# A change to a kernel

A Trainium2 kernel in raw Bass. Each change is traced through the code before it is run; then its result is given, and at the end why.

## The inputs

From the reference program:

~~~python
kernel_name = 'mk_decoder_postln_d1_seqx_r8_197fe4'
~~~

The reference program's inputs, by name, type and shape:

~~~text
x: float32 [16, 56, 256]
ctx_1024: float32 [16, 1500, 128]
L0_attn_Wq: float32 [16, 256, 16]
L0_attn_bq: float32 [16, 16]
L0_attn_Wk: float32 [16, 256, 16]
L0_attn_bk: float32 [16, 16]
L0_attn_Wv: float32 [16, 256, 16]
L0_attn_bv: float32 [16, 16]
L0_attn_Wo: float32 [256, 256]
L0_attn_bo: float32 [256]
L0_xattn_Wq: float32 [256, 2048]
L0_xattn_Wk: float32 [128, 2048]
L0_xattn_Wv: float32 [128, 2048]
L0_xattn_Wo: float32 [2048, 256]
L0_xattn_gq: float32 [128]
L0_xattn_gk: float32 [128]
L0_ffn_proj1: float32 [1024, 256]
L0_ffn_proj1_bias: float32 [1024]
L0_ffn_proj2: float32 [256, 1024]
L0_ffn_proj2_bias: float32 [256]
L0_ffn_gate_w: float32 [256, 8]
~~~

## The kernel

This version passes the check below. Parts that the changes do not touch are left out, as marked.

~~~python
import concourse.bass as bass
from concourse import mybir
from contextlib import ExitStack
F32 = mybir.dt.float32
F32R = mybir.dt.float32r
ALU = mybir.AluOpType
ACT = mybir.ActivationFunctionType
AX = mybir.AxisListType
B, T, E = 16, 56, 256
C, SK = 128, 1500
NH, HD = 16, 16
XH, XD = 16, 128
FF = 1024
P = 128
TOK = B * T
NT = TOK // P
EC = E // P
KT = 12
KP = SK // KT
UH = 8
UW = UH * T
# ... lines 22 to 25 left out
def overlay(nc, name, shape, dt=F32):
    with nc.sbuf_tensor(name, shape, dt) as t:
        return t
def rsqrt_refine(dve, link, y, a, t, gain=1.0):
# ... lines 30 to 33 left out
def linker(dve, sem):
    n = [0]
    def link(ins):
        n[0] += 1
        ins.then_inc(sem, 1)
        dve.wait_ge(sem, n[0])
    return link
def self_attention(nc, a, x_nat, xT, x1T_hi, x1T_lo, qo, wk_parts, xq_lo, x1_stored, vo_stored):
    ctx = ExitStack()
    with ctx:
        def sb(name, shape, dt=F32):
            return ctx.enter_context(nc.sbuf_tensor(name, shape, dt))
        def sem(name):
            return ctx.enter_context(nc.semaphore(name))
        PAIRS = B // 2
        NP = 4
# ... lines 50 to 52 left out
        wo = wk
# ... lines 54 to 57 left out
        parity = sb("sa_parity", [P, 2])
# ... lines 59 to 61 left out
        probs = sb("sa_probs", [P, NP, NH, 64])
        pT = sb("sa_pT", [P, 2, NH // 2, P])
        yT = sb("sa_yT", [P, EC, TOK])
# ... lines 65 to 73 left out
        ps = ctx.enter_context(nc.psum_tensor("sa_ps", [P, 8, 512], F32))
        scratch = qo[:, :, :].rearrange("p h t -> p (h t)")
        xwvT = scratch[:, 0:XH * C].rearrange("p (h c) -> p h c", h=XH)
        xwo = scratch[:, XH * C:XH * (C + E)].rearrange("p (h e) -> p h e", h=XH)
        vo = scratch[:, XH * (C + E):XH * (C + 2 * E)]
        xwq = scratch[:, XH * (C + 2 * E):XH * (C + 2 * E) + EC * XH * XD]
        xq_hi = wk_parts[:, :, :].rearrange("p s n -> p (s n)")
        WQ_PART = EC * XH * XD // PAIRS
        qk_loaded, v_loaded, bias_loaded, ident_loaded, x_loaded, o_loaded, xvo_loaded, xwq_loaded = (
# ... lines 83 to 88 stand in the diff
            sem("sa_qT_mm"), sem("sa_kT_mm"), sem("sa_v_mm"), sem("sa_qT_ready"), sem("sa_kT_ready"),
            sem("sa_v_low"), sem("sa_v_high"))
        s_mm, s_masked, max_ready, shifted, exped, sum_ready, normed = (
            sem("sa_s_mm"), sem("sa_s_masked"), sem("sa_max_ready"), sem("sa_shifted"), sem("sa_exped"),
            sem("sa_sum_ready"), sem("sa_normed"))
        pT_mm, pT_ready, y_mm, yT_ready = sem("sa_pT_mm"), sem("sa_pT_ready"), sem("sa_y_mm"), sem("sa_yT_ready")
        vo_mm, vo_ready, xq_hi_ready, xq_lo_ready = (
            sem("sa_vo_mm"), sem("sa_vo_ready"), sem("sa_xq_hi_ready"), sem("sa_xq_lo_ready"))
        o_mm, stat_ready, ln_table, x1_ready, x1T_mm, hi_ready, lo_ready, dve_chain, ln_log, ln_est = (
# ... lines 98 to 100 left out
        GROUPS = (0, 4), (4, NT)
        block = ctx.enter_context(nc.Block())
        @block.sync
        def _(sp):
# ... lines 105 to 111 left out
            sp.dma_start(x_nat[:, :, :], a.x.rearrange("(n p) e -> p n e", p=P)).then_inc(x_loaded, 16)
            sp.dma_start(bo[:, :], a.sa_bo.partition_broadcast(P)).then_inc(x_loaded, 16)
            sp.dma_start(xwvT, a.xv_wT.rearrange("(h d) c -> d h c", d=XD)).then_inc(xvo_loaded, 16)
# ... lines 115 to 124 stand in the diff
            pool.memset(vbd[:, :, :, :], 0.0).then_inc(cleared, 1)
            pool.memset(probs[:, :, :, :], 0.0).then_inc(cleared, 1)
            def shift(p):
                pr = probs[:, p % NP, :, 0:T]
                pool.wait_ge(max_ready, p + 1)
                pool.tensor_tensor(pr, pr, rmax[:, p % NP, :].unsqueeze(2).broadcast_to([P, NH, T]),
                                   ALU.subtract).then_inc(shifted, 1)
            def norm(p):
                pr = probs[:, p % NP, :, 0:T]
# ... lines 134 to 139 left out
            for p in range(PAIRS):
# ... lines 141 to 146 left out
                if p >= 5:
                    for n in ((0, 1, 2), (3, 4), (5, 6))[p - 5]:
                        pool.tensor_tensor(x_nat[:, n, :], x_nat[:, n, :], bo[:, :], ALU.add).then_inc(xb_ready, 1)
        @block.scalar
        def _(act):
# ... lines 152 to 162 left out
            def take_v(m):
# ... lines 164 to 166 left out
                act.activation(vbd[0:T, 4 * m:4 * m + 4, :, 0:HD],
                               ps[0:T, m, :].rearrange("p (b g d) -> p b g d", b=4, d=HD),
                               ACT.Copy).then_inc(v_low, 1)
# ... lines 170 to 173 left out
            def take_pT(p):
# ... lines 175 to 177 left out
                act.activation(pT[:, p % 2, :, :], ps[:, 0:2, :].rearrange("p k (g q) -> p (k g) q", q=P),
                               ACT.Copy).then_inc(pT_ready, 1)
            def take_y(p):
                act.wait_ge(y_mm, p + 1)
                for i in range(EC):
                    act.activation(yT[:, i, 2 * p * T:2 * (p + 1) * T], ps[:, 2 + p % 2, i * 128:i * 128 + 2 * T],
# ... lines 184 to 190 stand in the diff
                act.activation(lnl[:, tiles], lna[:, tiles], ACT.Ln).then_inc(ln_log, 1)
                act.wait_ge(ln_log, g + 1)
                act.activation(lny[:, tiles], lnl[:, tiles], ACT.Exp, scale=-0.5).then_inc(ln_est, 1)
            def x1T_high(n):
                act.wait_ge(x1T_mm, n + 1)
                act.activation(x1T_hi[:, :, n * P:(n + 1) * P],
                               ps[:, n % 2, 0:EC * P].rearrange("p (k t) -> p k t", k=EC),
                               ACT.Copy).then_inc(hi_ready, 1)
# ... lines 199 to 203 left out
            for p in range(PAIRS):
                take_pT(p)
                if p >= 1:
                    take_y(p - 1)
                if p + 3 < PAIRS:
# ... lines 209 to 223 stand in the diff
        def _(dve):
            link = linker(dve, dve_chain)
            dve.memset(pT[:, 0, 0:4, :], 0.0).then_inc(warm_set, 1)
            dve.wait_ge(bias_loaded, 48)
            for m in range(4):
                i, n = divmod(m, 2)
                dve.wait_ge(kT_mm, m + 1)
                for par in range(2):
                    dve.tensor_scalar(kT2[:, i, par, n * UW:(n + 1) * UW], ps[:, 4 + m, 0:UW],
                                      bias[:, 1, i:i + 1], parity[:, par:par + 1],
                                      ALU.add, ALU.mult).then_inc(kT_ready, 1)
# ... lines 235 to 239 left out
            def head_rows(p):
# ... lines 241 to 245 left out
                for i in range(EC):
                    for o in range(2):
# ... lines 248 to 251 left out
                        ).then_inc(s_masked, 1)
                dve.wait_ge(s_masked, 4 * (p + 1))
                dve.tensor_reduce(rmax[:, p % NP, :], probs[:, p % NP, :, 0:T], AX.X, ALU.max).then_inc(max_ready, 1)
            def row_sums(p):
# ... lines 256 to 258 left out
                link(dve.tensor_reduce(rsum[:, p % 2, :], probs[:, p % NP, :, 0:T], AX.X, ALU.add))
                dve.reciprocal(rsum[:, p % 2, :], rsum[:, p % 2, :]).then_inc(sum_ready, 1)
# ... lines 261 to 267 stand in the diff
                tiles = slice(*GROUPS[g])
                dve.wait_ge(stat_ready, tiles.stop)
                dve.tensor_scalar(lna[:, tiles], mv[:, tiles, 1], LN_EPS, None, ALU.add).then_inc(ln_table, 1)
            def normalise(g):
                tiles = slice(*GROUPS[g])
                dve.wait_ge(ln_table, g + 1)
                dve.wait_ge(ln_est, g + 1)
                link(rsqrt_refine(dve, link, lny[:, tiles], lna[:, tiles], lnt[:, tiles]))
                for n in range(*GROUPS[g]):
                    dve.tensor_scalar(z[:, n, :], z[:, n, :], mv[:, n, 0:1], lny[:, n:n + 1],
                                      ALU.subtract, ALU.mult).then_inc(x1_ready, 1)
            def x1T_low(n):
                dve.wait_ge(hi_ready, n + 1)
                dve.tensor_tensor(x1T_lo[:, :, n * P:(n + 1) * P],
                                  ps[:, n % 2, 0:EC * P].rearrange("p (k t) -> p k t", k=EC),
                                  x1T_hi[:, :, n * P:(n + 1) * P].bitcast(F32), ALU.subtract).then_inc(lo_ready, 1)
# ... lines 284 to 288 left out
            for p in range(PAIRS):
                if p + 1 < PAIRS:
                    row_sums(p + 1)
                if p + 3 < PAIRS:
                    head_rows(p + 3)
                if p >= 1:
                    part = slice((p - 1) * WQ_PART, p * WQ_PART)
# ... lines 296 to 315 stand in the diff
            pe.wait_ge(warm_set, 1)
            for _ in range(WARM):
                pe.matmul(ps[:, 0, :], pT[:, 0, 0, :], pT[:, 0, 0:4, :], start=True, stop=True)
            pe.wait_ge(qk_loaded, 64)
            for w, base, done in ((wq, 0, qT_mm), (wk, 4, kT_mm)):
                for m in range(4):
                    i, n = divmod(m, 2)
                    for k in range(EC):
                        mm = pe.matmul(ps[:, base + m, 0:UW], w[:, k, i * P:(i + 1) * P],
                                       xT[:, k, n * UW:(n + 1) * UW], start=(k == 0), stop=(k == EC - 1))
                    mm.then_inc(done, 1)
            def project_v(m):
# ... lines 328 to 330 left out
                for b in range(4 * m, 4 * m + 4):
                    for par in range(2):
                        for k in range(EC):
                            mm = pe.matmul(ps[64 * par:64 * par + T, m, (b % 4) * P:(b % 4 + 1) * P],
# ... lines 335 to 337 left out
                mm.then_inc(v_mm, 1)
            def scores(p):
                if p >= 1:
                    pe.wait_ge(s_masked, 4 * p)
# ... lines 342 to 345 left out
                for e in range(2):
                    b = 2 * p + e
                    for i in range(EC):
                        for r in range(4):
                            rows = slice(32 * r, 32 * r + 32)
                            col = 2 * T * i
                            mm = pe.matmul(ps[64 * e:64 * e + 64, 4 + r, col:col + 2 * T],
                                           qT[rows, i, b * T:b * T + 64], kT2[rows, i, :, b * T:(b + 1) * T],
                                           start=True, stop=True)
                mm.then_inc(s_mm, 1)
            def turn(p):
                pe.wait_ge(normed, p + 1)
                if p >= 1:
                    pe.wait_ge(pT_ready, p)
                else:
                    pe.wait_ge(v_low, 4)
                    pe.wait_ge(v_high, 4)
                    pe.wait_ge(ident_loaded, 16)
                for g in range(NH // 2):
                    mm = pe.transpose(ps[:, g // 4, (g % 4) * P:(g % 4 + 1) * P],
                                      probs[:, p % NP, 2 * g:2 * g + 2, :], ident[:, :])
                mm.then_inc(pT_mm, 1)
            def weigh(p):
                pe.wait_ge(pT_ready, p + 1)
                if p >= 2:
                    pe.wait_ge(yT_ready, 2 * (p - 1))
                for e in range(2):
                    for g in range(NH // 2):
                        r = 32 * (g % 4)
                        mm = pe.matmul(ps[r:r + 32, 2 + p % 2, (g // 4) * P + e * T:(g // 4) * P + (e + 1) * T],
                                       vbd[:, 2 * p + e, g, :], pT[:, p % 2, g, 64 * e:64 * e + T],
                                       start=True, stop=True)
                mm.then_inc(y_mm, 1)
            def project_out(n):
                if n == 0:
# ... lines 381 to 401 stand in the diff
                pe.wait_ge(x1_ready, n + 1)
                if n >= 2:
                    pe.wait_ge(lo_ready, n - 1)
                for k in range(EC):
                    mm = pe.transpose(ps[:, n % 2, k * P:(k + 1) * P], z[:, n, k * P:(k + 1) * P], ident[:, :])
                mm.then_inc(x1T_mm, 1)
            for p in range(3):
                scores(p)
                project_v(p)
            project_v(3)
            for p in range(PAIRS):
                if p + 3 < PAIRS:
                    scores(p + 3)
# ... lines 415 to 434 stand in the diff
               x1_stored, vo_stored):
    ctx = ExitStack()
    with ctx:
        def sb(name, shape, dt=F32):
            return ctx.enter_context(nc.sbuf_tensor(name, shape, dt))
        def sem(name):
            return ctx.enter_context(nc.semaphore(name))
        QH = 4
# ... lines 443 to 455 left out
        ps = ctx.enter_context(nc.psum_tensor("xq_ps", [P, 8, 512], F32))
# ... lines 457 to 463 left out
        V = (XH // QH) * NT
        TURN_LAG, QP_LAG = 2, 3
        @block.sync
        def _(sp):
# ... lines 468 to 470 left out
            sp.dma_start(wk_in, a.xk_w).then_inc(wk_loaded, 16)
            for b in range(2):
# ... lines 473 to 479 stand in the diff
                n, quarter = divmod(v, XH // QH)
                if v >= 4:
                    pe.wait_ge(qn_ready, v - 3)
                out, rows, cols = ps[:, v % 4, :], slice(n * P, (n + 1) * P), slice(quarter * 512, (quarter + 1) * 512)
                for k in range(EC):
                    pe.matmul(out, x1T_hi[:, k, rows], wq_hi[:, k, cols], start=(k == 0), stop=False)
                    pe.matmul(out, x1T_hi[:, k, rows], wq_lo[:, k, cols], start=False, stop=False)
                    mm = pe.matmul(out, x1T_lo[:, k, rows], wq_hi[:, k, cols], start=False, stop=(k == EC - 1))
                mm.then_inc(q_mm, 1)
            def turn(v):
                pe.wait_ge(qn_ready, v + 1)
                if v == 0:
                    pe.wait_ge(rest_loaded, 48)
                if v >= 2:
                    pe.wait_ge(qhT_ready, v - 1)
                for g in range(QH):
                    mm = pe.transpose(ps[:, 4 + v % 2, g * P:(g + 1) * P], qn[:, v % 4, g, :], ident[:, :])
                mm.then_inc(qT_mm, 1)
            def project_to_ctx(v):
# ... lines 499 to 501 left out
                for g in range(QH):
                    mm = pe.matmul(ps[:, 6 + v % 2, g * P:(g + 1) * P], wkT[:, QH * (v % (XH // QH)) + g, :],
                                   qhT[:, v % 2, g, :], start=True, stop=True)
                mm.then_inc(qp_mm, 1)
# ... lines 506 to 513 left out
        def _(act):
            act.wait_ge(gains_ready, 1)
            for v in range(V + TURN_LAG):
                if v < V:
# ... lines 518 to 520 left out
                    act.activation(sq[:, v % 2, :], ps[:, v % 4, :], ACT.Square).then_inc(squared, 1)
                if v >= TURN_LAG:
# ... lines 523 to 526 left out
                    act.activation(qhT[:, w % 2, :, :], ps[:, 4 + w % 2, :].rearrange("p (g t) -> p g t", g=QH),
                                   ACT.Copy, scale=gqk[:, 0:1]).then_inc(qhT_ready, 1)
                if v < V:
# ... lines 530 to 532 left out
                    act.activation(rs[:, v % 2, :], lg[:, v % 2, :], ACT.Exp, scale=-0.5).then_inc(table_ready, 1)
        @block.vector
        def _(dve):
            link = linker(dve, dve_chain)
            dve.wait_ge(rest_loaded, 48)
            dve.tensor_tensor(gqk[:, :], gains[:, 0:1], gains[:, 1:2], ALU.mult).then_inc(gains_ready, 1)
            for v in range(V + QP_LAG):
                i = v % 2
                if v < V:
                    dve.wait_ge(squared, v + 1)
                    link(dve.tensor_reduce(ss[:, i, :], sq[:, i, :].rearrange("p (h d) -> p h d", d=XD), AX.X, ALU.add))
                    dve.tensor_scalar(ss[:, i, :], ss[:, i, :], 1.0 / XD, RMS_EPS, ALU.mult, ALU.add
                                      ).then_inc(mean_ready, 1)
                if v >= QP_LAG:
                    w = v - QP_LAG
# ... lines 548 to 554 stand in the diff
                    dve.wait_ge(table_ready, v + 1)
                    link(rsqrt_refine(dve, link, rs[:, i, :], ss[:, i, :], rt[:, i, :]))
                    if v >= 4:
                        dve.wait_ge(qT_mm, v - 3)
                    dve.tensor_tensor(qn[:, v % 4, :, :], ps[:, v % 4, :].rearrange("p (h d) -> p h d", d=XD),
                                      rs[:, i, :].unsqueeze(2).broadcast_to([P, QH, XD]), ALU.mult
                                      ).then_inc(qn_ready, 1)
class Phase:
    def __init__(self, b=None, pair=None, i=0):
        self.b, self.pair, self.i = b, pair, i
    def shift(self, n):
        return Phase(self.b + n) if self.pair is None else Phase(None, self.pair, self.i + n)
    def at(self, per_phase, const):
        if self.pair is None:
            return per_phase * self.b + const
        return self.pair * (2 * per_phase) + (per_phase * self.i + const)
    def parity(self):
        return (self.i if self.b is None else self.b) % 2
    def within(self, first, last):
        return self.b is None or first <= self.b <= last
# ... lines 575 to 585 left out
def wait(eng, s, value):
    if not isinstance(value, int) or value > 0:
        eng.wait_ge(s, value)
STEPS = 2 * KT
SHIFT_LAG = KT + 2
DEN_LAG = SHIFT_LAG + 1
PV_LAG = SHIFT_LAG + 3
TD = 5
NPR = 6
WH = 6
def pos_s(ph, j):
    h, t = divmod(j, KT)
    if ph.b is not None:
        u = 2 * ph.b + h
        return KT * u + t + (u - 2 + (t > TD) if u >= 2 else 0)
    return ph.at(2 * (KT + 1), (KT + 1) * h + t - 2 + (t > TD))
def pos_d(ph, h):
    if ph.b is not None:
        u = 2 * ph.b + h
        return min(KT * u + TD + 1, STEPS * B) + u - 2
    return ph.at(2 * (KT + 1), (KT + 1) * h + TD - 1)
def bank_s(ph, j):
    h, t = divmod(j, KT)
    return pos_s(ph, j) % 2 if ph.b is not None else (h + t + (t > TD)) % 2
def bank_d(ph, h):
    return pos_d(ph, h) % 2 if ph.b is not None else (h + TD + 1) % 2
def closes(ph, j):
    return j % KT == TD and (ph.b is None or 2 <= 2 * ph.b + j // KT <= 2 * B + 1)
def lagged(ph, j, lag):
    y = j - lag
# ... lines 616 to 621 stand in the diff
    if j == 20:
        return (2, 0) if ph.within(-1, 13) else None
    return (1, j // 4 + 1)
def cross_attention(nc, a, qo, wk_parts, ctxT_in, probs, wk_in, wk_loaded, ctxT_loaded, vo, vo_loaded):
    ctx = ExitStack()
    with ctx:
        def sb(name, shape, dt=F32):
            return ctx.enter_context(nc.sbuf_tensor(name, shape, dt))
        def sem(name):
            return ctx.enter_context(nc.semaphore(name))
# ... lines 632 to 637 left out
        scores = sb("xa_scores", [P, STEPS, UH, T])
# ... lines 639 to 642 left out
        den = sb("xa_den", [KP, 2, UW])
# ... lines 644 to 648 left out
        rk = sb("xa_rk", [KP, 2, KT, XH])
# ... lines 650 to 652 left out
        s_ps = ctx.enter_context(nc.psum_tensor("xa_s_ps", [P, 2, 512], F32))
# ... lines 654 to 662 left out
        mean_ready, ln_ready, table_ready, rk_ready = (
# ... lines 664 to 667 left out
        s_done, s_taken = sem("xa_s_done"), sem("xa_s_taken")
        max_done, gmax_ready = sem("xa_max_done"), sem("xa_gmax_ready")
        shift_done, exp_done, den_done, pv_done = (
# ... lines 671 to 676 stand in the diff
                src = a.ctxT[ph.b] if ph.b is not None else a.ctxT[bass.ds(ph.at(1, 0), 1)].rearrange("o c k -> (o c) k")
                sp.dma_start(ctxT_in[:, ph.parity(), :, :].rearrange("c t p -> c (t p)"), src
                             ).then_inc(ctxT_loaded[ph.parity()], 16)
            def load_nat(ph):
                src = a.ctx[ph.b].rearrange("(p t) c -> p (t c)", t=KT) if ph.b is not None else \
                    a.ctx[bass.ds(ph.at(1, 0), 1)].rearrange("o (p t) c -> (o p) (t c)", t=KT)
                sp.dma_start(ctx_nat[:, ph.parity(), :, :].rearrange("p t c -> p (t c)"), src
                             ).then_inc(nat_loaded[ph.parity()], 16)
            def body(ph):
                if ph.within(-1, 14):
                    wait(sp, pv_done, ph.at(STEPS, 0))
                    load_nat(ph.shift(1))
                if ph.within(-1, 12):
                    wait(sp, hi_ready, ph.at(KT // 2, KT))
                    wait(sp, lo_ready, ph.at(KT // 2, KT))
                    load_ctxT(ph.shift(3))
                if ph.b == B - 1:
                    sp.wait_ge(k_done, STEPS * B)
                    sp.dma_start(vo[:, :, :], a.vo).then_inc(vo_loaded, 16)
            each_phase(sp, body, 12)
        @block.gpsimd
        def _(pool):
# ... lines 699 to 704 left out
            def body(ph):
# ... lines 706 to 708 left out
                for j in range(STEPS):
                    h, t = divmod(j, KT)
                    y = lagged(ph, j, SHIFT_LAG)
                    if y is not None and not vector_shifts(ph):
                        if y % KT == 0:
                            pool.wait_ge(gmax_ready, ph.at(2, y // KT + 1))
                        wait(pool, exp_done, ph.at(STEPS, y - 1))
# ... lines 716 to 734 stand in the diff
                        pool.tensor_tensor(spare[:, :], ones[:, 0:1], ones[:, 1:2], ALU.mult)
                        pool.partition_all_reduce(gmax[:, h, :], cmax[:, h, :], KP, bass_max
                                                  ).then_inc(gmax_ready, 1)
                    if t == 6 and ph.within(0, 15) and not (ph.b == 15 and h == 1):
                        q_low(ph.shift(h), 1 - h)
            each_phase(pool, body, 14)
        @block.scalar
        def _(act):
# ... lines 743 to 745 left out
            def split_high(ph, c):
                i = ph.parity()
                act.wait_ge(ctxT_loaded[i], 16 * (ph.b // 2 + 1) if ph.b is not None else
                            ph.pair * 16 + 16 * (ph.i // 2 + 1))
                if ph.within(2, B):
                    act.wait_ge(s_done, pos_s(ph.shift(-2), KT + 2 * c + 1) + 1)
                act.activation(ctxT_hi[:, i, 2 * c:2 * c + 2, :], ctxT_in[:, i, 2 * c:2 * c + 2, :],
                               ACT.Copy).then_inc(hi_ready, 1)
            def body(ph):
                for j in range(STEPS):
                    h, t = divmod(j, KT)
                    if ph.within(-1, 14):
                        wait(act, k_done, ph.at(STEPS, STEPS + j + 1))
                        wait(act, summed, ph.at(STEPS, STEPS + j - 1))
                        k_cols = k_ps[0:KP, j % 2, :, :].rearrange("p k n -> p (k n)")
                        for g in range(WH, UH):
                            head = UH * (j % 2) + g
                            own = k_cols[:, g * XD:(g + 1) * XD]
# ... lines 764 to 766 left out
                    if split_at(ph, j):
                        ahead, c = split_at(ph, j)
                        split_high(ph.shift(ahead), c)
                    if closes(ph, j):
                        n = ph.at(2, h - 1)
                        act.wait_ge(s_done, pos_d(ph, h) + 1)
                        wait(act, o_taken, ph.at(2, h - 2))
# ... lines 774 to 779 stand in the diff
                        wait(act, pv_done, ph.at(STEPS, y - NPR + 1))
                        wait(act, den_done, ph.at(STEPS, y - NPR + 1))
                        act.activation(probs[0:KP, y % NPR, :], shifted[:, y % 2, :], ACT.Exp).then_inc(exp_done, 1)
                    for step, ahead, g in ((13, 1, slice(0, 6)), (1, 0, slice(6, 12))):
                        if j == step and ph.shift(ahead).within(0, 15):
# ... lines 785 to 790 left out
                    if t == 4 and ph.within(0, 15) and not (ph.b == 15 and h == 1):
                        if h == 1:
                            act.wait_ge(s_done, pos_s(ph, KT - 1) + 1)
                        elif ph.b != 0:
                            act.wait_ge(s_done, pos_s(ph.shift(-1), STEPS - 1) + 1)
# ... lines 796 to 798 left out
            for c in range(4):
                part = slice(c * 512, (c + 1) * 512)
                act.activation(wk_hi[:, part], wk_in[:, part], ACT.Copy).then_inc(wk_hi_ready, 1)
# ... lines 802 to 804 left out
        def _(dve):
            def split_low(ph, c):
                i = ph.parity()
                dve.wait_ge(hi_ready, ph.at(KT // 2, c + 1))
                dve.tensor_tensor(ctxT_lo[:, i, 2 * c:2 * c + 2, :], ctxT_in[:, i, 2 * c:2 * c + 2, :],
                                  ctxT_hi[:, i, 2 * c:2 * c + 2, :].bitcast(F32), ALU.subtract).then_inc(lo_ready, 1)
# ... lines 811 to 817 stand in the diff
                        wait(dve, shift_done, ph.at(STEPS, j - STEPS + 1))
                        dve.tensor_tensor(scores[0:KP, j, :, :],
                                          s_ps[0:KP, bank_s(ph, j), 0:UW].rearrange("p (g q) -> p g q", q=T),
                                          rk[:, ph.parity(), t, UH * h:UH * h + UH].unsqueeze(2)
                                          .broadcast_to([KP, UH, T]), ALU.mult).then_inc(s_taken, 1)
                    if (ph.within(-1, 14) and j >= 1) or (ph.within(0, 15) and j == 0):
                        i = (j - 1) % STEPS
                        dve.wait_ge(squared, ph.at(STEPS, STEPS + j))
                        dve.tensor_reduce(ss[:, i // 2, UH * (i % 2):UH * (i % 2) + WH],
                                          sq[:, i % 2, :].rearrange("p (g d) -> p g d", d=XD), AX.X, ALU.add
                                          ).then_inc(summed, 1)
                    if ph.within(0, 15) and t >= 1:
                        dve.wait_ge(s_taken, pos_s(ph, j) + 1)
                        if t == 1:
                            wait(dve, gmax_ready, ph.at(2, h - 1))
                            dve.tensor_tensor(cmax[:, h, :], score_slot(j), score_slot(j - 1), ALU.max
                                              ).then_inc(max_done, 1)
                        else:
                            wait(dve, max_done, ph.at(2 * (KT - 1), (KT - 1) * h + t - 1))
                            dve.tensor_tensor(cmax[:, h, :], score_slot(j), cmax[:, h, :], ALU.max
                                              ).then_inc(max_done, 1)
                    for step, ahead, g in ((13, 1, slice(0, 6)), (1, 0, slice(6, 12))):
# ... lines 840 to 842 left out
                        if j == step:
                            dve.wait_ge(summed, ph.at(STEPS, STEPS + KT if ahead else STEPS))
                            dve.tensor_scalar(ss[:, g, :], ss[:, g, :], 1.0 / XD, RMS_EPS, ALU.mult, ALU.add
                                              ).then_inc(mean_ready, 1)
                        if j == step + 1:
                            dve.wait_ge(table_ready, ph.at(2, n))
                            count = [0]
                            def link(ins):
                                count[0] += 1
                                ins.then_inc(newton, 1)
                                dve.wait_ge(newton, ph.at(6, 3 * (n - 1) + count[0]))
                            rsqrt_refine(dve, link, rk[:, ph.shift(ahead).parity(), g, :], ss[:, g, :], nt[:, g, :],
                                         XD ** -0.5).then_inc(rk_ready, 1)
                    y = lagged(ph, j, SHIFT_LAG)
                    if y is not None and vector_shifts(ph):
                        if y % KT == 0:
                            dve.wait_ge(gmax_ready, ph.at(2, y // KT + 1))
                        dve.wait_ge(shift_done, ph.at(STEPS, y))
# ... lines 861 to 866 stand in the diff
                                          ).then_inc(s_taken, 1)
                        dve.wait_ge(s_taken, pos_d(ph, h) + 1)
                        dve.scalar_tensor_tensor(rden[:, :], lden[:, :], 2.0, rden[:, :], ALU.subtract, ALU.mult
                                                 ).then_inc(den_step, 1)
                        dve.wait_ge(den_step, ph.at(2, h - 1))
                        dve.wait_ge(pv_done, ph.at(STEPS, KT * (h - 1)))
                        dve.scalar_tensor_tensor(qo[:, UH * h:UH * h + UH, ph.shift(-1).tokens()],
# ... lines 874 to 888 left out
        def _(pe):
# ... lines 890 to 899 left out
            def body(ph):
                for j in range(STEPS):
# ... lines 902 to 925 left out
                    if y is not None:
                        ty, hy, of = y % KT, (y // KT) % 2, ph.shift(y // STEPS)
# ... lines 928 to 937 left out
def output_and_mlp(nc, a, qo, hT_hi, hT_lo, vo, vo_lo, vo_loaded):
    ctx = ExitStack()
    with ctx:
        def sb(name, shape, dt=F32):
            return ctx.enter_context(nc.sbuf_tensor(name, shape, dt))
        def sem(name):
            return ctx.enter_context(nc.semaphore(name))
        FC = FF // P
# ... lines 946 to 970 left out
        ps = ctx.enter_context(nc.psum_tensor("om_ps", [P, 8, 512], F32))
# ... lines 972 to 975 left out
        z_mm, stat_ready, ln_a, ln_l, ln_y, x2_ready, xb_ready = (
            sem("om_z_mm"), sem("om_stat_ready"), sem("om_ln_a"),
            sem("om_ln_l"), sem("om_ln_y"), sem("om_x2_ready"), sem("om_xb_ready"))
        x2T_mm, x2T_hi_ready, x2T_lo_ready, h_mm, h_ready, h_hi_ready, h_lo_ready, y_mm, out_ready, stored, dve_chain = (
            sem("om_x2T_mm"), sem("om_x2T_hi_ready"), sem("om_x2T_lo_ready"), sem("om_h_mm"), sem("om_h_ready"),
# ... lines 981 to 986 stand in the diff
        def _(sp):
            sp.dma_start(x1[:, :, :], a.x1.rearrange("(n p) e -> p n e", p=P)).then_inc(x1_loaded, 16)
# ... lines 989 to 993 left out
            for n in range(NT):
                sp.wait_ge(out_ready, n + 1)
                sp.dma_start(a.out[n * P:(n + 1) * P, :], z[:, n, :]).then_inc(stored, 16)
            sp.wait_ge(stored, 16 * NT)
        @block.gpsimd
        def _(pool):
# ... lines 1000 to 1003 left out
            for n in range(NT):
                pool.wait_ge(x2_ready, n + 1)
                pool.tensor_tensor(xb[:, n, :], z[:, n, :], b2[:, :], ALU.add).then_inc(xb_ready, 1)
        @block.scalar
        def _(act):
            def q_high(n):
                for s in range(2):
# ... lines 1011 to 1015 left out
                    if n == 0:
                        for c in range(4 * s, 4 * s + 4):
                            act.activation(vo_hi[:, 2 * c:2 * c + 2, :], vo[:, 2 * c:2 * c + 2, :],
                                           ACT.Copy).then_inc(vo_hi_ready, 1)
            def table(i, g, count):
                tiles = slice(*GROUPS[i][g])
                act.wait_ge(ln_a, count)
                act.activation(lnl[:, i, tiles], lna[:, i, tiles], ACT.Ln).then_inc(ln_l, 1)
                act.wait_ge(ln_l, count)
                act.activation(lny[:, i, tiles], lnl[:, i, tiles], ACT.Exp, scale=-0.5).then_inc(ln_y, 1)
            def x2T_high(n):
                act.wait_ge(x2T_mm, n + 1)
                act.activation(x2T_hi[:, :, n * P:(n + 1) * P],
                               ps[:, n % 2, 0:EC * P].rearrange("p (k t) -> p k t", k=EC),
                               ACT.Copy).then_inc(x2T_hi_ready, 1)
# ... lines 1031 to 1034 left out
            for w, hi in ((w1, w1_hi), (w2, w2_hi)):
                act.activation(hi[:, :, :], w[:, :, :], ACT.Copy).then_inc(w_hi_ready, 1)
            for n in range(2, NT):
                q_high(n)
            table(0, 0, 1)
            for n in range(0, 4):
                x2T_high(n)
            table(0, 1, 2)
# ... lines 1043 to 1049 stand in the diff
                if m >= NHB:
                    act.wait_ge(h_lo_ready, m - NHB + 1)
                act.activation(h_in[:, m % NHB, :], ps[:, 2 + m % 4, 0:UW], ACT.Gelu,
                               bias=b1[:, f:f + 1]).then_inc(h_ready, 1)
                act.wait_ge(h_ready, m + 1)
                if m == 0:
                    act.wait_ge(z_mm, NT)
                    act.wait_ge(q_lo_ready, 2 * NT)
                act.activation(hT_hi[:, f, n * UW:(n + 1) * UW], h_in[:, m % NHB, :], ACT.Copy
# ... lines 1059 to 1063 left out
        def _(dve):
            link = linker(dve, dve_chain)
# ... lines 1066 to 1077 left out
            def stats(i, n, bank, done, other):
                dve.wait_ge(done, n + 1)
                link(dve.tensor_tensor(z[:, n, :], ps[:, bank, 0:E], other[:, n, :], ALU.add))
                link(dve.bn_stats(stat[:, n, :], z[:, n, :]))
                dve.bn_aggr(mv[:, n, :], stat[:, n, :]).then_inc(stat_ready, 1)
# ... lines 1083 to 1101 left out
            for n in range(NT):
# ... lines 1103 to 1106 left out
                stats(0, n, 4 + n % 4, z_mm, x1)
# ... lines 1108 to 1112 left out
                    for tile in range(0, 4):
                        x2T_low(tile)
            variances(0, 1, 2)
# ... lines 1116 to 1122 stand in the diff
                dve.tensor_tensor(hT_lo[:, f, n * UW:(n + 1) * UW], h_in[:, m % NHB, :],
                                  hT_hi[:, f, n * UW:(n + 1) * UW].bitcast(F32), ALU.subtract).then_inc(h_lo_ready, 1)
            for n in range(NT):
                dve.wait_ge(xb_ready, n + 1)
                stats(1, n, (6, 7, 0, 1)[n % 4], y_mm, xb)
                for g in range(3):
                    if n == GROUPS[1][g][1] - 1:
# ... lines 1130 to 1132 left out
        def _(pe):
# ... lines 1134 to 1137 left out
            def project_out(n):
                if n >= 4:
                    pe.wait_ge(stat_ready, n - 3)
                for h in range(XH):
                    if h % UH == 0:
                        pe.wait_ge(q_hi_ready, 2 * n + h // UH + 1)
                        pe.wait_ge(q_lo_ready, 2 * n + h // UH + 1)
                    if n == 0:
                        pe.wait_ge(vo_lo_ready, h // 2 + 1)
                    m = (2 * n + h // UH) % 4
                    mm = three(ps[:, 4 + n % 4, 0:E], q_hi[:, m, h % UH, :], q_lo[:, m, h % UH, :],
                               vo_hi[:, h, :], vo_lo[:, h, :], h == 0, h == XH - 1)
                mm.then_inc(z_mm, 1)
            def turn(n):
                pe.wait_ge(x2_ready, n + 1)
                if n >= 2:
                    pe.wait_ge(x2T_lo_ready, n - 1)
                for k in range(EC):
                    mm = pe.transpose(ps[:, n % 2, k * P:(k + 1) * P], z[:, n, k * P:(k + 1) * P], ident[:, :])
                mm.then_inc(x2T_mm, 1)
            def up(n):
                pe.wait_ge(x2T_lo_ready, HALF_TILES[n])
                if n == 0:
                    pe.wait_ge(stat_ready, 6)
# ... lines 1162 to 1167 stand in the diff
                        cols = slice(n * UW, (n + 1) * UW)
                        mm = three(ps[:, 2 + m % 4, 0:UW], w1_hi[:, k, f * P:(f + 1) * P],
                                   w1_lo[:, k, f * P:(f + 1) * P], x2T_hi[:, k, cols], x2T_lo[:, k, cols],
                                   k == 0, k == EC - 1)
                    mm.then_inc(h_mm, 1)
            for n in range(NT - 1):
                project_out(n)
            pe.wait_ge(x1_loaded, 32)
            for n in range(4):
# ... lines 1177 to 1184 stand in the diff
                if n >= 4:
                    pe.wait_ge(stat_ready, NT + n - 3)
                rows = slice(n * P, (n + 1) * P)
                for f in range(FC):
                    mm = three(ps[:, (6, 7, 0, 1)[n % 4], 0:E], hT_hi[:, f, rows], hT_lo[:, f, rows],
                               w2_hi[:, f, :], w2_lo[:, f, :], f == 0, f == FC - 1)
                mm.then_inc(y_mm, 1)
class Arrays:
    pass
def program(nc, a):
    with ExitStack() as outer:
        vo_loaded = outer.enter_context(nc.semaphore("vo_loaded"))
        with ExitStack() as ctx:
            qo = ctx.enter_context(nc.sbuf_tensor("qo", [P, XH, TOK], F32))
            vo = overlay(nc, "vo", [P, XH, E])
            wk_parts = ctx.enter_context(nc.sbuf_tensor("wk_parts", [P, 2, XH * XD], F32R))
            ctxT_in = ctx.enter_context(nc.sbuf_tensor("ctxT_in", [P, 2, KT, KP], F32))
            probs = ctx.enter_context(nc.sbuf_tensor("probs", [P, NPR, UW], F32))
# ... lines 1203 to 1206 left out
            vo_stored = ctx.enter_context(nc.semaphore("vo_stored"))
            xT = overlay(nc, "xT", [P, EC, TOK])
            with nc.sbuf_tensor("x1T_lo", [P, EC, TOK], F32R) as x1T_lo, \
                    nc.sbuf_tensor("x1T_hi", [P, EC, TOK], F32R) as x1T_hi, \
                    nc.sbuf_tensor("xq_lo", [P, EC * XH * XD], F32R) as xq_lo, \
                    nc.sbuf_tensor("x_nat", [P, NT, E], F32) as x_nat:
# ... lines 1213 to 1216 left out
        hT_hi = outer.enter_context(nc.sbuf_tensor("hT_hi", [P, FF // P, TOK], F32R))
        hT_lo = outer.enter_context(nc.sbuf_tensor("hT_lo", [P, FF // P, TOK], F32R))
        vo_lo = outer.enter_context(nc.sbuf_tensor("vo_lo", [P, XH, E], F32R))
        output_and_mlp(nc, a, qo, hT_hi, hT_lo, vo, vo_lo, vo_loaded)
def kernel(**inputs):
# ... lines 1222 to 1259 left out
    a.vo = nc.dram_tensor("vo_scratch", (P, XH, E), F32, kind="Internal").ap()
# ... lines 1261 to 1263 left out
~~~

## The check

Each version is built for the chip and then run in the instruction-level simulator with its race detector on. The run must end, and the outputs must be finite and agree with the reference within bounds. A version can fail by a data race, a semaphore race, a deadlock, NaN or inf, wrong values, a read of memory that it has not written, or a refusal by the build. The simulator fills memory that was never written with NaN and refuses most reads of bytes that still belong to an earlier tile.

## Change 1, to the kernel above

~~~diff
--- before.py
+++ after.py
@@ -83,6 +83,8 @@
             sem("sa_qk_loaded"), sem("sa_v_loaded"), sem("sa_bias_loaded"), sem("sa_ident_loaded"),
             sem("sa_x_loaded"), sem("sa_o_loaded"), sem("sa_xvo_loaded"), sem("sa_xwq_loaded"))
         WARM = 3
+        VO_BESIDE = {5: (0, 1), 6: (2, 3), 7: (4,)}
+        OUT_BESIDE = {6: (0, 1), 7: (2, 3)}
         warm_set = sem("sa_warm_set")
         cleared, xb_ready = sem("sa_cleared"), sem("sa_xb_ready")
         qT_mm, kT_mm, v_mm, qT_ready, kT_ready, v_low, v_high = (
@@ -115,10 +117,13 @@
             sp.dma_start(xwo, a.xo_w.rearrange("(h d) e -> d h e", d=XD)).then_inc(xvo_loaded, 16)
             sp.wait_ge(kT_mm, 4)
             sp.dma_start(wo[:, :, :], a.sa_wo.rearrange("(k p) n -> p k n", p=P)).then_inc(o_loaded, 16)
+            sp.wait_ge(vo_ready, XH // 4)
+            half = XH * E // 2
+            sp.dma_start(a.vo.rearrange("p h e -> p (h e)")[:, 0:half], vo[:, 0:half]).then_inc(vo_stored, 16)
             sp.wait_ge(x1_ready, NT)
             sp.dma_start(a.x1.rearrange("(n p) e -> p n e", p=P), z[:, :, :]).then_inc(x1_stored, 16)
             sp.wait_ge(vo_ready, XH // 2)
-            sp.dma_start(a.vo.rearrange("p h e -> p (h e)"), vo).then_inc(vo_stored, 16)
+            sp.dma_start(a.vo.rearrange("p h e -> p (h e)")[:, half:], vo[:, half:]).then_inc(vo_stored, 16)
         @block.gpsimd
         def _(pool):
             pool.memset(qT[:, :, TOK:TOK + 8], 0.0).then_inc(cleared, 1)
@@ -184,7 +189,7 @@
                                    ACT.Identity, bias=bias[:, 2, i:i + 1]).then_inc(yT_ready, 1)
             def take_vo(m):
                 act.wait_ge(vo_mm, m + 1)
-                act.activation(vo[:, m * 2 * E:(m + 1) * 2 * E], ps[:, 2 + m % 2, :], ACT.Copy).then_inc(vo_ready, 1)
+                act.activation(vo[:, m * 2 * E:(m + 1) * 2 * E], ps[:, 6 + m % 2, :], ACT.Copy).then_inc(vo_ready, 1)
             def table(g):
                 tiles = slice(*GROUPS[g])
                 act.wait_ge(ln_table, g + 1)
@@ -209,15 +214,18 @@
                     exp(p + 3)
                 part = slice(p * WQ_PART, (p + 1) * WQ_PART)
                 act.activation(xq_hi[:, part], xwq[:, part], ACT.Copy).then_inc(xq_hi_ready, 1)
+                for m in VO_BESIDE.get(p, ()):
+                    take_vo(m)
+            table(0)
             take_y(PAIRS - 1)
-            table(0)
-            for m in range(4):
-                take_vo(m)
+            take_vo(5)
+            x1T_high(0)
+            x1T_high(1)
+            take_vo(6)
             table(1)
-            for n in range(*GROUPS[0]):
-                x1T_high(n)
-            for m in range(4, XH // 2):
-                take_vo(m)
+            x1T_high(2)
+            x1T_high(3)
+            take_vo(7)
             for n in range(*GROUPS[1]):
                 x1T_high(n)
         @block.vector
@@ -261,7 +269,7 @@
             def stats(n):
                 dve.wait_ge(o_mm, n + 1)
                 dve.wait_ge(xb_ready, n + 1)
-                link(dve.tensor_tensor(z[:, n, :], ps[:, 4 + n % 4, 0:E], z[:, n, :], ALU.add))
+                link(dve.tensor_tensor(z[:, n, :], ps[:, 4 + n % 2, 0:E], z[:, n, :], ALU.add))
                 link(dve.bn_stats(stat[:, n, :], z[:, n, :]))
                 dve.bn_aggr(mv[:, n, :], stat[:, n, :]).then_inc(stat_ready, 1)
             def variances(g):
@@ -296,20 +304,22 @@
                     dve.wait_ge(xq_hi_ready, p)
                     dve.tensor_tensor(xq_lo[:, part], xwq[:, part], xq_hi[:, part].bitcast(F32), ALU.subtract
                                       ).then_inc(xq_lo_ready, 1)
-            for n in range(*GROUPS[0]):
-                stats(n)
+                for n in OUT_BESIDE.get(p, ()):
+                    stats(n)
             variances(0)
             stats(4)
             normalise(0)
             stats(5)
             stats(6)
             variances(1)
+            x1T_low(0)
+            x1T_low(1)
             part = slice((PAIRS - 1) * WQ_PART, PAIRS * WQ_PART)
             dve.wait_ge(xq_hi_ready, PAIRS)
             dve.tensor_tensor(xq_lo[:, part], xwq[:, part], xq_hi[:, part].bitcast(F32), ALU.subtract
                               ).then_inc(xq_lo_ready, 1)
             normalise(1)
-            for n in range(NT):
+            for n in range(2, NT):
                 x1T_low(n)
         @block.tensor
         def _(pe):
@@ -381,21 +391,20 @@
                     pe.wait_ge(o_loaded, 16)
                     pe.wait_ge(s_masked, 4 * PAIRS)
                 pe.wait_ge(yT_ready, 2 * ((n * P + P - 1) // (2 * T) + 1))
-                if n >= 4:
-                    pe.wait_ge(stat_ready, n - 3)
+                if n >= 2:
+                    pe.wait_ge(stat_ready, n - 1)
                 for k in range(EC):
-                    mm = pe.matmul(ps[:, 4 + n % 4, 0:E], yT[:, k, n * P:(n + 1) * P], wo[:, k, :],
+                    mm = pe.matmul(ps[:, 4 + n % 2, 0:E], yT[:, k, n * P:(n + 1) * P], wo[:, k, :],
                                    start=(k == 0), stop=(k == EC - 1))
                 mm.then_inc(o_mm, 1)
             def project_vo(m):
                 if m == 0:
                     pe.wait_ge(xvo_loaded, 32)
-                if m < 2:
-                    pe.wait_ge(yT_ready, 2 * PAIRS)
-                else:
+                    pe.wait_ge(s_masked, 4 * PAIRS)
+                if m >= 2:
                     pe.wait_ge(vo_ready, m - 1)
                 for h in (2 * m, 2 * m + 1):
-                    mm = pe.matmul(ps[:, 2 + m % 2, (h % 2) * E:(h % 2 + 1) * E], xwvT[:, h, :], xwo[:, h, :],
+                    mm = pe.matmul(ps[:, 6 + m % 2, (h % 2) * E:(h % 2 + 1) * E], xwvT[:, h, :], xwo[:, h, :],
                                    start=True, stop=True)
                 mm.then_inc(vo_mm, 1)
             def turn_x1(n):
@@ -415,20 +424,20 @@
                 turn(p)
                 if p >= 1:
                     weigh(p - 1)
-                if p == PAIRS - 2:
-                    for n in range(3):
-                        project_out(n)
-                if p == PAIRS - 1:
-                    project_out(3)
+                for n in OUT_BESIDE.get(p, ()):
+                    project_out(n)
+                for m in VO_BESIDE.get(p, ()):
+                    project_vo(m)
             weigh(PAIRS - 1)
             for n in range(4, NT):
                 project_out(n)
-            for m in range(4):
-                project_vo(m)
-            for n in range(*GROUPS[0]):
-                turn_x1(n)
-            for m in range(4, XH // 2):
-                project_vo(m)
+            project_vo(5)
+            turn_x1(0)
+            turn_x1(1)
+            project_vo(6)
+            turn_x1(2)
+            turn_x1(3)
+            project_vo(7)
             for n in range(*GROUPS[1]):
                 turn_x1(n)
 def query_path(nc, a, x1T_hi, x1T_lo, qo, wk_parts, xq_lo, wk_in, ctxT_in, wk_loaded, ctxT_loaded,
@@ -473,7 +482,7 @@
                 sp.dma_start(ctxT_in[:, b, :, :].rearrange("c t p -> c (t p)"), a.ctxT[b]
                              ).then_inc(ctxT_loaded[b], 16)
             sp.wait_ge(x1_stored, 16)
-            sp.wait_ge(vo_stored, 16)
+            sp.wait_ge(vo_stored, 32)
         @block.tensor
         def _(pe):
             def project(v):
@@ -548,7 +557,7 @@
                     n, quarter = divmod(w, XH // QH)
                     dve.wait_ge(qp_mm, w + 1)
                     if w == 0:
-                        dve.wait_ge(vo_stored, 16)
+                        dve.wait_ge(vo_stored, 32)
                     dve.tensor_copy(qo[:, QH * quarter:QH * (quarter + 1), n * P:(n + 1) * P],
                                     ps[:, 6 + w % 2, :].rearrange("p (g t) -> p g t", g=QH)).then_inc(qp_ready, 1)
                 if v < V:
@@ -616,6 +625,10 @@
     return y if ph.b is None or 0 <= STEPS * ph.b + y < STEPS * B else None
 def vector_shifts(ph):
     return ph.b is not None and ph.b >= B - 1
+def scalar_scales(ph):
+    return ph.b is not None and ph.b == B - 1
+def vector_adds(ph, y):
+    return ph.b is not None and ph.b == B and y % 2 == 1
 def split_at(ph, j):
     if j % 4 or not ph.within(-1, 14):
         return None
@@ -671,6 +684,19 @@
             sem("xa_shift_done"), sem("xa_exp_done"), sem("xa_den_done"), sem("xa_pv_done"))
         o_taken = sem("xa_o_taken")
         block = ctx.enter_context(nc.Block())
+        def add_den(eng, ph, y):
+            hy = (y // KT) % 2
+            wait(eng, exp_done, ph.at(STEPS, y + 1))
+            if y % KT == 1:
+                closing = ph if y > 0 else ph.shift(-1)
+                if closing.b is None or 2 * closing.b + hy >= 2:
+                    wait(eng, s_done, pos_d(closing, hy) + 1)
+                eng.tensor_tensor(den[:, hy, :], probs[0:KP, y % NPR, :], probs[0:KP, (y - 1) % NPR, :], ALU.add
+                                  ).then_inc(den_done, 2)
+            else:
+                wait(eng, den_done, ph.at(STEPS, y))
+                eng.tensor_tensor(den[:, hy, :], probs[0:KP, y % NPR, :], den[:, hy, :], ALU.add
+                                  ).then_inc(den_done, 1)
         @block.sync
         def _(sp):
             def load_ctxT(ph):
@@ -716,19 +742,8 @@
                         pool.tensor_tensor(shifted[:, y % 2, :], score_slot(y), gmax[:, (y // KT) % 2, :],
                                            ALU.subtract).then_inc(shift_done, 1)
                     y = lagged(ph, j, DEN_LAG)
-                    if y is not None and y % KT:
-                        hy = (y // KT) % 2
-                        wait(pool, exp_done, ph.at(STEPS, y + 1))
-                        if y % KT == 1:
-                            closing = ph if y > 0 else ph.shift(-1)
-                            if closing.b is None or 2 * closing.b + hy >= 2:
-                                wait(pool, s_done, pos_d(closing, hy) + 1)
-                            pool.tensor_tensor(den[:, hy, :], probs[0:KP, y % NPR, :], probs[0:KP, (y - 1) % NPR, :], ALU.add
-                                               ).then_inc(den_done, 2)
-                        else:
-                            wait(pool, den_done, ph.at(STEPS, y))
-                            pool.tensor_tensor(den[:, hy, :], probs[0:KP, y % NPR, :], den[:, hy, :], ALU.add
-                                               ).then_inc(den_done, 1)
+                    if y is not None and y % KT and not vector_adds(ph, y):
+                        add_den(pool, ph, y)
                     if ph.within(0, 15) and t == KT - 1:
                         wait(pool, max_done, ph.at(2 * (KT - 1), (KT - 1) * (h + 1)))
                         wait(pool, shift_done, ph.at(STEPS, KT * (h - 1)))
@@ -774,6 +789,16 @@
                         act.activation(lden[:, :], s_ps[:, bank_d(ph, h), 0:UW], ACT.Ln).then_inc(den_ln, 1)
                         act.wait_ge(den_ln, n)
                         act.activation(rden[:, :], lden[:, :], ACT.Exp, scale=-1.0).then_inc(den_table, 1)
+                    if scalar_scales(ph):
+                        act.wait_ge(s_done, pos_s(ph, j) + 1)
+                        if j in (0, 6):
+                            act.wait_ge(rk_ready, ph.at(2, 1 + j // 6))
+                        act.wait_ge(shift_done, ph.at(STEPS, j - STEPS + 1))
+                        for g in range(UH):
+                            own = act.activation(scores[0:KP, j, g, :],
+                                                 s_ps[0:KP, bank_s(ph, j), g * T:(g + 1) * T], ACT.Copy,
+                                                 scale=rk[:, ph.parity(), t, UH * h + g:UH * h + g + 1])
+                        own.then_inc(s_taken, 1)
                     y = lagged(ph, j, SHIFT_LAG)
                     if y is not None:
                         wait(act, shift_done, ph.at(STEPS, y + 1))
@@ -811,7 +836,7 @@
             def body(ph):
                 for j in range(STEPS):
                     h, t = divmod(j, KT)
-                    if ph.within(0, 15):
+                    if ph.within(0, 15) and not scalar_scales(ph):
                         wait(dve, s_done, pos_s(ph, j) + 1)
                         if j in (0, 6):
                             dve.wait_ge(rk_ready, ph.at(2, 1 + j // 6))
@@ -861,6 +886,9 @@
                         dve.wait_ge(exp_done, ph.at(STEPS, y - 1))
                         dve.tensor_tensor(shifted[:, y % 2, :], score_slot(y), gmax[:, (y // KT) % 2, :],
                                           ALU.subtract).then_inc(shift_done, 1)
+                    y = lagged(ph, j, DEN_LAG)
+                    if y is not None and y % KT and vector_adds(ph, y):
+                        add_den(dve, ph, y)
                     if closes(ph, j):
                         dve.wait_ge(den_table, ph.at(2, h - 1))
                         dve.tensor_tensor(lden[:, :], s_ps[:, bank_d(ph, h), 0:UW], rden[:, :], ALU.mult
@@ -981,6 +1009,7 @@
             sem("om_h_hi_ready"), sem("om_h_lo_ready"), sem("om_y_mm"),
             sem("om_out_ready"), sem("om_stored"), sem("om_dve_chain"))
         GROUPS = ((0, 4), (4, 7)), ((0, 4), (4, 6), (6, 7))
+        TURN_BEFORE = 5
         HALF_TILES = (4, NT)
         block = ctx.enter_context(nc.Block())
         @block.sync
@@ -1043,7 +1072,7 @@
             act.wait_ge(b_loaded, 32)
             for m in range(2 * FC):
                 n, f = divmod(m, FC)
-                if m == FC:
+                if m == TURN_BEFORE:
                     for tile in range(4, NT):
                         x2T_high(tile)
                 act.wait_ge(h_mm, m + 1)
@@ -1116,7 +1145,7 @@
             normalise(0, 1, 2)
             for m in range(2 * FC):
                 n, f = divmod(m, FC)
-                if m == FC:
+                if m == TURN_BEFORE:
                     for tile in range(4, NT):
                         x2T_low(tile)
                 dve.wait_ge(h_hi_ready, m + 1)
@@ -1162,6 +1191,9 @@
                     pe.wait_ge(w_lo_ready, 2)
                 for f in range(FC):
                     m = n * FC + f
+                    if m == TURN_BEFORE:
+                        for tile in range(4, NT):
+                            turn(tile)
                     if m >= 4:
                         pe.wait_ge(h_ready, m - 3)
                     for k in range(EC):
@@ -1177,8 +1209,6 @@
                 turn(n)
             project_out(NT - 1)
             up(0)
-            for n in range(4, NT):
-                turn(n)
             up(1)
             for n in range(NT):
                 pe.wait_ge(h_lo_ready, FC if n < 3 else 2 * FC)
~~~

### Trace

1. Hunks in order.
 - Self attention: VO_BESIDE and OUT_BESIDE tables.
 - The `vo` store is split in two DMAs on `vo_stored`.
 - `take_vo` and `project_vo` move to banks 6+m%2.
 - Act, DVE and PE sequences are reordered. `stats` and `project_out` use banks 4+n%2.
 - Query path waits for `vo_stored` 32.
 - Cross attention: new `scalar_scales` (b == 15) and `vector_adds` (b == 16, odd y). `add_den` becomes shared. The act queue gets the scaling of `scores` from `s_ps`, incrementing `s_taken`. DVE drops it for b == 15 and gains den adds.
 - MLP: `turn`, `x2T_high` and `x2T_low` of tiles 4..6 move to m == 5.

2. Store split. Each m writes 2E columns, so `vo_ready` 4 covers 8E = half. The second DMA waits for 8. Both add 16 and both printed readers wait for 32, the full total. The early wait on sp follows every earlier load, `wo` included, so it withholds no input.

3. Banks 6 and 7. Does a score still sit there at p = 5? `scores(7)` is issued at p = 4, and `project_vo(0)` waits `s_masked` 32 = 8·4, after DVE's last read. For m = 2, `vo_ready` 1 covers take_vo(0); m = 7 waits 6, covering take_vo(5). Banks hold.

4. Banks 4 and 5. `project_out(2)` waits `stat_ready` 1 (stats(0) read bank 4), and n = 6 waits 5 (stats(4)). `project_out(0)` waits `s_masked` 32. `yT_ready` demands are 4, 6, 8, 10, 12, 14, 16. At PE p = 7, n = 3 needs 10, given by take_y(4) at act p = 5. Closed.

5. Deadlock in the tail? Act `table(0)` now precedes take_y(7). It needs stats(3), hence project_out(3) with yT 10 and stat 2: both exist earlier. project_out(6) needs yT 16 (act after table(0)) and stat 5 (DVE before normalise(0)). turn_x1(2) needs `lo_ready` 1: DVE x1T_low(0) after variances(1), needing hi_ready 1, act after take_vo(5), needing vo_mm 6, which PE issues before turn_x1(0). take_vo(6) needs project_vo(6), gated by turn_x1(1) and vo_ready 5. normalise(1) needs table(1), then turn_x1(4) needs lo_ready 3. No cycle. `xb_ready` for stats(3) is 4, reached at pool p = 6.

6. MLP m = 5. PE inside up(0) turns tiles 4..6 into banks 0, 1, 0 with waits `x2T_lo_ready` 3, 4, 5. Act and DVE do their parts at their own m = 5. Act's m = 4 needs h_mm 5, issued before. PE turn(6) needs low(4), which DVE issues after m = 4. up(1) still waits for 7. The order is consistent. `normalise(0, 1, 2)` precedes the loop, so x2_ready arrives.

7. `add_den` on DVE at b = 16, odd y. For y%12 == 1 it adds 2 to `den_done`; otherwise it waits `den_done` ≥ 24b + y, the other engine's previous add, and pool likewise waits for DVE's. Here y runs from −15 (python parity of −15 is 1), so the alternation is strict. For y%KT == 1 it waits s_done of the closing denominator, and the value before is 24b+y−1 complete: pool's previous add is y−2 (y%KT = 11 odd, so a DVE add), same queue. exp_done is waited for. No mixed increment shows in the middle of a group.

8. `s_taken` in phase 15. Positions: u = 30 gives `pos_s` = 360 + t + 28 + (t>5): j = 0..5 are 388..393, j = 6 is 395. `pos_d(15, 0)` = 366 + 28 = 394. Phase 14, j = 23 (u = 29) is 348 + 11 + 27 + 1 = 387. Before the change every `s_taken` increment came from DVE in position order. Now 388..393 come from act, 394 from DVE (the closing `lden` multiply), 395 from act.

9. Question: can act's increment for 395 land before DVE's for 394? DVE at j = 5 waits `s_taken` 394 (act's j = 5), does the max and the shift, then the close: `tensor_tensor(lden, s_ps[bank_d], rden)` incrementing `s_taken`, then `dve.wait_ge(s_taken, pos_d(ph, h) + 1)` = 395. Act after scaling j = 5 waits shift_done for y = −9, issued by DVE before the close, and does the exp. At j = 6 it waits `s_done` 396, `rk_ready` 32 (DVE j = 2) and `shift_done` 360 − 17 = 343 (phase 14). None names DVE's close. `s_done` 396 needs PE to refill bank 1, last held by position 393, which act itself released. PE's own wait line is left out; with two alternating banks the release it needs is 394.

10. So both increments may raise 394 to 395. DVE's wait for 395, meant to prove its own multiply wrote `lden` before `scalar_tensor_tensor` reads it, can be met by act's. The Trainium skill's VectorE page says same-engine read-after-write needs a semaphore, so queue order does not rescue it. PE's reuse of bank 0 at position 396 relies on the same value. The same pattern recurs at j = 17/18: positions 406, 407, 408.

11. The entry to phase 15: DVE's 387 against act's 388. Act at phase 14, j = 23 waits `summed` 24·14 + 46, which DVE gives at j = 22, before its 387 multiply. At phase 15, j = 0 act waits rk_ready 31 and shift_done 337, both older. PE's 388 needs bank 0, held by 386. So DVE's wait for 388 at j = 23 can be met by act's increment too. No printed line closes this one either.

12. Operands of the act scaling: PSUM read, SBUF write, scale a [KP,1] slice; legal. Only the eighth activation increments; the queue is strict FIFO.

13. Weighing: reordering in self attention and the MLP holds. The shared `s_taken` counter has increments from two queues with no order between them, against waits that need a specific one. In likely timing values stay right, but the detector would report the semaphore first. PE's hidden waits are the only remaining uncertainty. Forecast: a semaphore race.

Verdict before the run: it fails with a semaphore race (chance of passing: 17 in 100).

### Result

The version failed with a semaphore race.

~~~text
SemaphoreRace: Activation (I-4868) increments semaphore 183:xa_s_taken from 388 to 389 and is not ordered after DVE (I-6940)'s wait for it >= 388, which can be met by DVE (I-6936) (incremented it to 388) and also by this update: on hardware the wait may pass after either.
~~~

## Trying a fix

Step 11 already found this: DVE's `s_taken` wait for 388 counts its own update for position 387, and Activation's 388 to 389 is unordered against both. Scaling must first wait for every earlier position; this also mends 394/395 (steps 9 and 10) and 407/408.

~~~diff
--- before.py
+++ after.py
@@ -791,4 +791,5 @@
                         act.activation(rden[:, :], lden[:, :], ACT.Exp, scale=-1.0).then_inc(den_table, 1)
                     if scalar_scales(ph):
+                        act.wait_ge(s_taken, pos_s(ph, j))
                         act.wait_ge(s_done, pos_s(ph, j) + 1)
                         if j in (0, 6):
~~~

The new wait asks for 388, 395 and 408 at `j` 0, 6 and 18, exactly DVE's last updates, so all `s_taken` increments form one chain. DVE's closes need only Activation's work from `j` 5 and 17 or earlier, so no cycle appears. Phase 16 has only DVE updates, after its wait for 414. The remaining risk is a fault this one hid, in shared `den_done`, the eight activations with one increment, or the MLP reordering. Chance of passing: 85 in 100.

The patched version passed the check.

The run confirms that the one added wait removes the reported race, and that nothing it hid fails this check; the patched version was not run on a chip. It cures the fault. Scaling at `j` 6 and 18 can no longer overlap DVE's closing multiplies. At other `j` except 0 the wait asks only for Activation's own last update, so a wait at 0, 6 and 18 would likely suffice (not run).

## Why change 1 failed

The rule behind the message, where every increment adds 1 as here: an increment that a `>=` wait does not count must be ordered after that wait, or after the increments that the wait counts; otherwise it can meet the wait in place of a counted one. Before the change DVE made every `s_taken` increment, in position order.

A chip may be harmed: the Trainium skill's VectorE page measures stale same-engine reads without a semaphore. That fits the closing multiply, directly followed by `scalar_tensor_tensor`. At the reported wait, in phase 14, a `tensor_reduce` intervenes, and in that page's measurements one intervening op removed the stale read (not run for this kernel).

The trace in hindsight. The forecast was right. Step 8 decided it by splitting `s_taken` between two queues, and step 11 reached the reported wait. Steps 9 and 10 describe a sibling at the closes, which the message does not name; the patched version orders it too, though no run tested it alone. Step 7 is false twice. "pool's previous add is y−2" is DVE's, y = −13. "the alternation is strict" fails because −13 and −11 are both DVE adds, −12 being skipped. Its conclusion stands. Steps 9 and 11 leaned on PE's left-out wait. The pass supports the closings of steps 2 to 7 in the simulator only.

To carry over. When part of a loop's work moves to another engine but keeps incrementing the same counting semaphore, check at each handover that the new engine's increment is ordered after the old engine's last one, even where the only waits that count that last one are the old engine's own.
